# A change to a kernel

A Trainium2 kernel in raw Bass. Each change is traced through the code before it is run; then its result is given, and at the end why.

## The inputs

From the reference program:

~~~python
kernel_name = 'mk_perceiver_d1_seqx_r8_a9fd08'
~~~

The reference program's inputs, by name, type and shape:

~~~text
x: float32 [16, 64, 128]
ctx_1024: float32 [16, 1601, 128]
mask_BxSxS2_if1: int32 [16, 64, 1601]
L0_xattn_Wq: float32 [128, 128]
L0_xattn_bq: float32 [128]
L0_xattn_Wk: float32 [128, 128]
L0_xattn_bk: float32 [128]
L0_xattn_Wv: float32 [128, 128]
L0_xattn_bv: float32 [128]
L0_xattn_Wo: float32 [128, 128]
L0_xattn_bo: float32 [128]
L0_attn_Wq: float32 [1024, 128]
L0_attn_Wk: float32 [1024, 128]
L0_attn_Wv: float32 [1024, 128]
L0_attn_Wo: float32 [128, 1024]
L0_attn_rel_bias: float32 [32, 16]
L0_ffn_router_w: float32 [128, 8]
L0_ffn_router_b: float32 [8]
L0_ffn_w1: float32 [8, 128, 512]
L0_ffn_b1: float32 [8, 512]
L0_ffn_w2: float32 [8, 512, 128]
L0_ffn_b2: float32 [8, 128]
~~~

## The kernel

This version passes the check below. Parts that the changes do not touch are left out, as marked.

~~~python
from contextlib import ExitStack
import concourse.bass as bass
from concourse import mybir
F32 = mybir.dt.float32
F32R = mybir.dt.float32r
BF16 = mybir.dt.bfloat16
I32 = mybir.dt.int32
U32 = mybir.dt.uint32
ALU = mybir.AluOpType
ACT = mybir.ActivationFunctionType
AX = mybir.AxisListType
P = 128
B, SQ, D, SK = 16, 64, 128, 1601
NH, DK = 16, 8
NG = 4
KS = 96
NT = -(-SK // P)
TAIL = SK - (NT - 1) * P
SKP = SK + SK % 2
CH = 4
CW = [512, 512, 512, TAIL]
NJ = 8
UNITS = CH * NJ
TOK = B * SQ
NTT = TOK // P
EPS = 1e-5
MASKED = -10000.0
MARK = -125.0 * 2.0 ** 60
MARK_TO_MASKED = 80.0 * 2.0 ** -60
CHUNK_STEPS = {0: (1, 3, 0), 1: (1, 3, 1), 2: (1, 3, 2), 3: (2, 0, 0), 4: (2, 0, 1), 5: (2, 0, 2),
               6: (2, 1, 0), 7: (2, 1, 1), 8: (2, 1, 2), 10: (2, 2, 0), 11: (2, 2, 1), 12: (2, 2, 2)}
UNIT_SLOTS = [2, 3, 3, 3, 3, 2, 4, 4, 4, 4, 0, 0, 0]
UNIT_AT = [sum(UNIT_SLOTS[:t]) for t in range(NT)]
MAX_SLOT = 10
RELOC = 2 * 6 * 16
def tile_rows(t):
    return P if t < NT - 1 else TAIL
def cross_attention(nc, io, keep):
    ou, xall, cst, ones = keep.ou, keep.x, keep.constants, keep.ones
    ctxb, ctail, mraw = keep.context, keep.tail, keep.mask_raw
    with ExitStack() as ctx:
        def sb(name, shape, dt=F32):
            return ctx.enter_context(nc.sbuf_tensor(name, shape, dt))
        def sem(name):
            return ctx.enter_context(nc.semaphore(name))
        kst = [sb(f"key_stack{i}", [KS + 2, NG, SKP], F32R) for i in range(2)]
        vx = sb("values", [P, 2, NT, 2 * P])
        st_hi = sb("keys_hi", [P, SK], F32R)
        st_lo = sb("keys_lo", [P, SK], F32R)
        ctxT = sb("context_T", [P, 2, 512])
        probs = sb("probs", [P, 2, 1024])
        q1 = [sb(f"q_pass1_{i}", [KS, 1024], F32R) for i in range(2)]
        q2 = [sb(f"q_pass2_{i}", [KS + 2, 1024], F32R) for i in range(2)]
        qr = sb("q_roles", [P, NG, TOK])
        a1 = [sb(f"mark_pass1_{i}", [P, SK], BF16) for i in range(2)]
        a2 = [sb(f"mark_pass2_{i}", [SQ, SK], BF16) for i in range(2)]
        sjunk = sb("masked_scores_junk", [P, 2, 512], BF16)
        mx = sb("chunk_max", [P, 2, NJ, CH])
        mxr = sb("row_max", [P, NJ])
        asum = sb("mark_sum", [P, 2])
        flr = sb("max_floor", [P, 2])
        negm = sb("neg_max", [P, NJ])
        mh = sb("neg_max_hi_lo", [P, 2 * NJ])
        mrow = sb("neg_max_rows", [2 * NJ, 2, P])
        flag = sb("any_masked", [1, 2], I32)
        xn = sb("x_normed", [P, NTT, D])
        ajunk = xn[:, :, :].rearrange("p t d -> p (t d)").bitcast(BF16)[:, 0:SK]
        xnT = sb("x_normed_T", [P, TOK])
        bst = sb("ln_stats", [P, NTT, 6])
# ... lines 70 to 82 left out
        s2 = [ctx.enter_context(nc.psum_tensor(f"scores{i}", [P, 1024], F32)) for i in range(2)]
        s1 = [ctx.enter_context(nc.psum_tensor(f"scores_rows{i}", [P, 512], F32)) for i in range(2)]
        po = ctx.enter_context(nc.psum_tensor("out_acc", [P, 512], F32))
        pc = ctx.enter_context(nc.psum_tensor("chunk", [P, 512], F32))
        const_landed = sem("const_landed")
        x_landed = sem("x_landed")
        w_landed = sem("w_landed")
        kvw_landed = sem("kvw_landed")
        ctx_landed = [sem(f"ctx_landed{i}") for i in range(2)]
        mask_landed = sem("mask_landed")
        mark_ready = sem("mark_ready")
        mark2_ready = sem("mark2_ready")
        q1_ready = sem("q1_ready")
        q2_ready = sem("q2_ready")
        reloc_landed = [sem(f"reloc_landed{i}") for i in range(2)]
        negmax_landed = sem("negmax_landed")
        tp_ready = sem("tp_ready")
        ctxT_copied = sem("ctxT_copied")
        kproj_ready = sem("kproj_ready")
        khi_ready = sem("khi_ready")
        klo_ready = sem("klo_ready")
        vproj_ready = sem("vproj_ready")
        v_copied = sem("v_copied")
        unit_ready = sem("unit_ready")
        unit_done = sem("unit_done")
        marksum_ready = sem("marksum_ready")
        max_chain = sem("max_chain")
        negmax_ready = sem("negmax_ready")
        negmax_rows = sem("negmax_rows")
        negmax_copied = sem("negmax_copied")
        scores_ready = sem("scores_ready")
        exp_done = sem("exp_done")
        pv_done = sem("pv_done")
# ... lines 116 to 132 left out
        def one(ap, b):
            return ap[b] if isinstance(b, int) else ap[bass.ds(b, 1)].squeeze(0)
        @block.sync
        def _(sp):
            sp.dma_start(xall[:, :, :], io["x"].rearrange("b s d -> (b s) d").rearrange("(t p) d -> p t d", p=P)).then_inc(x_landed, 16)
            sp.dma_start(cst[:, :], io["constants"]).then_inc(const_landed, 16)
            def load_ctx(b, par):
                src = one(io["ctx"], b)
                if not (isinstance(b, int) and b < 2):
                    sp.wait_ge(tp_ready, CH * (b - 1))
                sp.dma_start(ctxb[:, par, :, :, :].rearrange("p c j d -> p c (j d)"),
                             src[0:3 * 512, :].rearrange("(c p j) d -> p c (j d)", p=P, j=4)).then_inc(ctx_landed[par], 16)
                sp.dma_start(ctail[:, par, :], src[3 * 512:SK, :]).then_inc(ctx_landed[par], 16)
            def load_mask(b):
                if not (isinstance(b, int) and b < 1):
                    sp.wait_ge(mark_ready, b)
                for r in range(2):
                    sp.dma_start(mraw[SQ * r:SQ * r + SQ, :], one(io["mask"], b)).then_inc(mask_landed, 16)
            def relocate(b, par, half, roles=(0, 1, 2)):
                sp.wait_ge(klo_ready, CH * b + 2 * (half + 1))
                lo, hi = (0, 1024) if half == 0 else (1024, SK)
                if half == 0 and not (isinstance(b, int) and b < 2):
                    sp.wait_ge(scores_ready, NT * (b - 2) + 8)
                for role in roles:
                    src = (st_hi, st_lo, st_hi)[role]
                    for g in range(NG):
                        sp.dma_start(kst[par][32 * role:32 * role + 32, g, lo:hi].bitcast(F32),
                                     src[32 * g:32 * g + 32, lo:hi].bitcast(F32)).then_inc(reloc_landed[half], 16)
            def send_negmax(b, par):
                sp.wait_ge(negmax_copied, b + 1)
                sp.wait_ge(q2_ready, b + 1)
                for r in range(2):
                    sp.dma_start(q2[par][KS + r:KS + r + 1, :].rearrange("p (k c) -> p k c", c=P).bitcast(F32),
                                 mrow[NJ * r:NJ * r + NJ, par, :]).then_inc(negmax_landed, 16)
            load_ctx(0, 0)
            sp.dma_start(wk[:, :], io["Wk"]).then_inc(kvw_landed, 16)
            sp.dma_start(wv[:, :], io["Wv"]).then_inc(kvw_landed, 16)
            sp.dma_start(bk[:, :], io["bk"].rearrange("(p a) -> p a", a=1)).then_inc(kvw_landed, 16)
            sp.dma_start(wq[:, :], io["Wq"]).then_inc(w_landed, 16)
            with nc.allow_non_contiguous_dma(reason="a bias of 128 values"):
                for r in range(3):
                    sp.dma_start(bqr[32 * r:32 * r + 32, :], io["bq"].rearrange("(g c) -> c g", c=32)).then_inc(w_landed, 16)
            load_mask(0)
            load_ctx(1, 1)
            relocate(0, 0, 0)
            relocate(0, 0, 1)
            load_mask(1)
            relocate(1, 1, 0, (0, 1))
            send_negmax(0, 0)
            relocate(1, 1, 0, (2,))
            def batch(b, par, chunks, pass1):
                if chunks:
                    load_ctx(b + 2, par)
                    load_mask(b + 2)
                if pass1:
                    relocate(b + 1, 1 - par, 1)
                if chunks:
                    relocate(b + 2, par, 0, (0, 1))
                if pass1:
                    send_negmax(b + 1, 1 - par)
                if chunks:
                    relocate(b + 2, par, 0, (2,))
            with sp.Fori(0, B // 2 - 1) as i:
                batch(2 * i, 0, True, True)
                batch(2 * i + 1, 1, True, True)
            batch(B - 2, 0, False, True)
            sp.wait_ge(tp_ready, CH * B)
            keep.weights.load(sp, io)
            sp.wait_ge(mark_ready, B)
            keep.weights.load_rest(sp, io)
        @block.gpsimd
        def _(pool):
            for k in range(2):
                pool.memset(kst[k][KS:KS + 2, :, :].bitcast(F32), 1.0).then_inc(ones_ready, 1)
            pool.wait_ge(ones_ready, 2)
            pool.memset(vx[:, 1, :, :], 0.0).then_inc(ones_ready, 1)
            pool.wait_ge(ones_ready, 3)
            for k in range(2):
                pool.memset(kst[k][0:KS, :, SK:SKP].bitcast(F32), 0.0).then_inc(ones_ready, 1)
            pool.memset(vx[:, 1, :, :].rearrange("p t (h e) -> p (t h) e", e=16)[:, :, DK:DK + 1], 1.0).then_inc(init_done, 1)
            pool.wait_ge(ones_ready, 5)
            def spread(dst, b, ready):
                out = dst[0:KS, :].rearrange("p (g h q) -> p g h q", g=NG, h=4)
                for h in range(4):
                    op = pool.tensor_tensor(out[:, :, h, :], qr[0:KS, :, b * SQ:(b + 1) * SQ] if isinstance(b, int)
                                            else qr[0:KS, :, bass.ds(b * SQ, SQ)],
                                            bd[:, h:h + 1].unsqueeze(1).to_broadcast([KS, NG, SQ]), ALU.mult)
                op.then_inc(ready, 1)
            def marks(b, par):
                if not (isinstance(b, int) and b < 2):
                    pool.wait_ge(unit_done, UNITS * (b - 1))
                pool.wait_ge(mask_landed, 32 * (b + 1))
                pool.sem_inc(pool_passed, 1)
                pool.tensor_scalar(a1[par][:, :], mraw[:, :], 0, MARK, ALU.is_le, ALU.mult).then_inc(mark_ready, 1)
            def marks2(b, par):
                pool.wait_ge(mark_ready, b + 1)
                pool.sem_inc(pool_passed, 1)
                pool.tensor_copy(a2[par][:, :], a1[par][0:SQ, :]).then_inc(mark2_ready, 1)
            marks(0, 0)
            pool.wait_ge(const_landed, 16)
            pool.wait_ge(qr_ready, NG)
            spread(q1[0], 0, q1_ready)
            spread(q2[0], 0, q2_ready)
            marks2(0, 0)
            spread(q1[1], 1, q1_ready)
            marks(1, 1)
            spread(q2[1], 1, q2_ready)
            marks2(1, 1)
            def batch(b, par):
                pool.wait_ge(unit_ready, UNITS * (b + 1))
                pool.sem_inc(pool_passed, 1)
                spread(q1[par], b + 2, q1_ready)
                marks(b + 2, par)
                pool.wait_ge(scores_ready, NT * (b + 1))
                pool.sem_inc(pool_passed, 1)
                spread(q2[par], b + 2, q2_ready)
                marks2(b + 2, par)
            with pool.Fori(0, B // 2 - 1) as i:
                batch(2 * i, 0)
                batch(2 * i + 1, 1)
        @block.scalar
        def _(act):
# ... lines 255 to 259 left out
            def chunk_copy(b, par, c, step, pc=pc):
                q = CH * b + c
                w = CW[c]
                if step == 0:
                    act.wait_ge(tp_ready, q + 1)
                    if c < 3:
                        nc.scalar.activation(ctxT[:, c % 2, :].rearrange("d (p j) -> d j p", j=4),
                                             pc[:, :].rearrange("d (j p) -> d j p", j=4), ACT.Copy).then_inc(ctxT_copied, 1)
                    else:
                        nc.scalar.activation(ctxT[:, c % 2, 0:w], pc[:, 0:w], ACT.Copy).then_inc(ctxT_copied, 1)
                elif step == 1:
                    act.wait_ge(kproj_ready, q + 1)
                    if not (isinstance(b, int) and b < 1):
                        act.wait_ge(reloc_landed[c // 2], RELOC * b)
                    nc.scalar.activation(st_hi[:, 512 * c:512 * c + w], pc[:, 0:w], ACT.Identity, bias=bk[:, 0:1]).then_inc(khi_ready, 1)
                else:
                    act.wait_ge(vproj_ready, q + 1)
                    if not (isinstance(b, int) and b < 2):
                        act.wait_ge(pv_done, NT * (b - 2) + min(4 * c + 3, NT - 1) + 3)
                    n = 4 if c < 3 else 1
                    r = P if c < 3 else TAIL
                    nc.scalar.activation(vx[0:r, par, 4 * c:4 * c + n, :].rearrange("p t (h e) -> p t h e", e=16)[:, :, :, 0:DK],
                                         pc[0:r, 0:n * P].rearrange("p (t h d) -> p t h d", t=n, d=DK), ACT.Copy).then_inc(v_copied, 1)
            def exp(b, par, t):
                s = NT * b + t
                k = (NT * par + t) % 2
                r = tile_rows(t)
                act.wait_ge(scores_ready, s + 1)
                act.wait_ge(pv_done, s + 1)
                nc.scalar.activation(probs[0:r, k, :], s2[k][0:r, :], ACT.Exp).then_inc(exp_done, 1)
            def mark_sum(b, par):
                act.wait_ge(mark_ready, b + 1)
                nc.scalar.activation(ajunk[:, :], a1[par][:, :], ACT.Identity, accum_out=asum[:, par:par + 1]).then_inc(marksum_ready, 1)
            def query_hi(g):
                act.wait_ge(qp_ready, g + 1)
                nc.scalar.activation(qr[0:KS, g, :].bitcast(F32R), s2[(g + 1) % 2][0:KS, :], ACT.Identity,
                                     bias=bqr[:, g:g + 1]).then_inc(qhi_ready, 1)
# ... lines 297 to 299 left out
            for c in (0, 2):
                for k in (c, c + 1):
                    chunk_copy(0, 0, k, 0, (pc, po)[k % 2])
                if c == 2:
                    query_hi(0)
                    query_hi(1)
                for step in (1, 2):
                    for k in (c, c + 1):
                        chunk_copy(0, 0, k, step, (pc, po)[k % 2])
            query_hi(2)
            query_hi(3)
            act.wait_ge(xnT_ready, 1)
            mark_sum(0, 0)
            for c in range(3):
                for step in range(3):
                    chunk_copy(1, 1, c, step)
            def batch(b, par, chunks, pass1):
                for t in range(NT):
                    ahead, c, step = CHUNK_STEPS.get(t - 1, (9, 0, 0))
                    if (ahead == 1 and pass1) or (ahead == 2 and chunks):
                        chunk_copy(b + ahead, (par + ahead) % 2, c, step)
                    exp(b, par, t)
                    if t == 3 and pass1:
                        mark_sum(b + 1, 1 - par)
                if chunks:
                    ahead, c, step = CHUNK_STEPS[NT - 1]
                    chunk_copy(b + ahead, par, c, step)
            with act.Fori(0, B // 2 - 1) as i:
                batch(2 * i, 0, True, True)
                batch(2 * i + 1, 1, True, True)
            batch(B - 2, 0, False, True)
            batch(B - 1, 1, False, False)
        @block.tensor
        def _(pe):
            def turn_tokens():
                for n in range(NTT):
                    pe.wait_ge(xn_ready, n + 1)
                    last = nc.tensor.transpose(s2[0][:, P * n:P * n + P], xn[:, n, :], ident)
                last.then_inc(xnT_ready, 1)
            def query(g):
                pe.wait_ge(xnT_copied, 1)
                if g >= 2:
                    pe.wait_ge(qr_ready, g - 1)
                for n in range(2):
                    last = nc.tensor.matmul(s2[(g + 1) % 2][0:KS, 512 * n:512 * n + 512], wqr[:, g, :, :].rearrange("p r c -> p (r c)"),
                                            xnT[:, 512 * n:512 * n + 512], start=True, stop=True)
                last.then_inc(qp_ready, 1)
            def chunk(b, par, c, step, pc=pc):
                q = CH * b + c
                w = CW[c]
                if step == 0:
                    if c == 0:
                        pe.wait_ge(ctx_landed[par], 16 * (b - par) + 32)
                    if not isinstance(b, int) or b > 0:
                        pe.wait_ge(v_copied, q)
                    elif c >= 2:
                        pe.wait_ge(v_copied, c - 1)
                    for j in range(4 if c < 3 else 1):
                        last = (nc.tensor.transpose(pc[:, P * j:P * j + P], ctxb[:, par, c, j, :], ident) if c < 3 else
                                nc.tensor.transpose(pc[:, 0:TAIL], ctail[:, par, :], ident[0:TAIL, 0:TAIL]))
                    last.then_inc(tp_ready, 1)
                elif step == 1:
                    pe.wait_ge(ctxT_copied, q + 1)
                    nc.tensor.matmul(pc[:, 0:w], wk[:, :], ctxT[:, c % 2, 0:w], start=True, stop=True).then_inc(kproj_ready, 1)
                else:
                    pe.wait_ge(klo_ready, q + 1)
                    for j in range(4 if c < 3 else 1):
                        r = P if c < 3 else TAIL
                        last = nc.tensor.matmul(pc[0:r, P * j:P * j + P], ctxT[:, c % 2, P * j:P * j + r], wv[:, :], start=True, stop=True)
                    last.then_inc(vproj_ready, 1)
            def unit(b, par, k):
                c, j = divmod(k, NJ)
                u = UNITS * b + k
                if k == 0:
                    pe.wait_ge(q1_ready, b + 1)
                if k in (0, 2 * NJ):
                    pe.wait_ge(reloc_landed[c // 2], RELOC * (b + 1))
                if not (isinstance(b, int) and u < 2):
                    pe.wait_ge(unit_done, u - 1)
                w = CW[c] + CW[c] % 2
                nc.tensor.matmul(s1[k % 2][:, 0:w], q1[par][0:KS, P * j:P * j + P],
                                 kst[par][0:KS, j // 2, 512 * c:512 * c + w], start=True, stop=True).then_inc(unit_ready, 1)
            def max_rows(b, par):
                pe.wait_ge(negmax_ready, b + 1)
                nc.tensor.transpose(s1[0][0:2 * NJ, 0:P], mh[:, :], ident)
                nc.tensor.matmul(s1[0][0:1, P:P + 1], asum[:, par:par + 1], ones[:, :], start=True, stop=True).then_inc(negmax_rows, 1)
            def score_rows(par, t, p0, p1, first):
                k = (NT * par + t) % 2
                r = tile_rows(t)
                for g in range(NG):
                    last = nc.tensor.matmul(s2[k][0:r, 256 * g:256 * g + 256], kst[par][p0:p1, g, P * t:P * t + r],
                                            q2[par][p0:p1, 256 * g:256 * g + 256], start=first and g % 2 == 0, stop=True,
                                            skip_group_check=True)
                return last
            def mark_scores(par, t):
                k = (NT * par + t) % 2
                r = tile_rows(t)
                for f in range(3):
                    for n in range(2):
                        nc.tensor.matmul(s2[k][0:r, 512 * n:512 * n + 512], a2[par][:, P * t:P * t + r],
                                         mrhs[:, f, :, :].rearrange("p h q -> p (h q)"), start=False, stop=True, skip_group_check=True)
            def scores(b, par, t, masked):
                if t == 0:
                    pe.wait_ge(negmax_landed, 32 * (b + 1))
                pe.wait_ge(exp_done, NT * b + t + 1)
                with pe.If(masked > 0):
                    score_rows(par, t, 0, KS, True)
                    mark_scores(par, t)
                    score_rows(par, t, KS, KS + 2, False).then_inc(scores_ready, 1)
                with pe.Else():
                    score_rows(par, t, 0, KS + 2, True).then_inc(scores_ready, 1)
            def pv(b, par, t, half):
                s = NT * b + t
                k = (NT * par + t) % 2
                r = tile_rows(t)
                if half == 0:
                    pe.wait_ge(exp_done, s + 3)
                    if t == 0:
                        pe.wait_ge(out_bank_free, b + 1)
                for c in range(4):
                    j = 4 * half + c
                    last = nc.tensor.matmul(po[32 * c:32 * c + 32, P * half:P * half + P], vx[0:r, par, t, 32 * j:32 * j + 32],
                                            probs[0:r, k, P * j:P * j + P], start=(t == 0 and half == 0), stop=(t == NT - 1), skip_group_check=True)
                if half == 1:
                    last.then_inc(pv_done, 1)
            pe.wait_ge(const_landed, 16)
# ... lines 426 to 430 left out
            for c in (0, 2):
                for k in (c, c + 1):
                    chunk(0, 0, k, 0, (pc, po)[k % 2])
                if c == 2:
                    query(0)
                    query(1)
                for step in (1, 2):
                    for k in (c, c + 1):
                        chunk(0, 0, k, step, (pc, po)[k % 2])
                if c == 0:
                    turn_tokens()
            query(2)
            query(3)
            for n in range(9):
                chunk(1, 1, n // 3, n % 3)
                for k in range(4 * n, min(4 * n + 4, UNITS)):
                    unit(0, 0, k)
            max_rows(0, 0)
            def batch(b, par, chunks, pass1):
                pe.wait_ge(negmax_copied, b + 1)
                pe.wait_ge(mark2_ready, b + 1)
                pe.sem_inc(pe_passed, 1)
                masked = pe.value_load(flag[0:1, par:par + 1], min_val=0, max_val=1)
                for t in range(NT):
                    scores(b, par, t, masked)
                    fill = list(range(UNIT_AT[t], UNIT_AT[t] + UNIT_SLOTS[t])) if pass1 else []
                    for half in range(2):
                        if fill:
                            unit(b + 1, 1 - par, fill.pop(0))
                        if t > 0:
                            pv(b, par, t - 1, half)
                    if len(fill) > 1:
                        unit(b + 1, 1 - par, fill.pop(0))
                    ahead, c, step = CHUNK_STEPS.get(t, (9, 0, 0))
                    if (ahead == 1 and pass1) or (ahead == 2 and chunks):
                        chunk(b + ahead, (par + ahead) % 2, c, step)
                    for k in fill:
                        unit(b + 1, 1 - par, k)
                    if t == MAX_SLOT and pass1:
                        max_rows(b + 1, 1 - par)
                pv(b, par, NT - 1, 0)
                pv(b, par, NT - 1, 1)
            with pe.Fori(0, B // 2 - 1) as i:
                batch(2 * i, 0, True, True)
                batch(2 * i + 1, 1, True, True)
            batch(B - 2, 0, False, True)
            batch(B - 1, 1, False, False)
        @block.vector
        def _(dve):
            seq = [0]
            def link(op):
                seq[0] += 1
                op.then_inc(dve_seq, 1)
                dve.wait_ge(dve_seq, seq[0])
# ... lines 485 to 507 left out
            dve.wait_ge(const_landed, 16)
            for f, w in enumerate((1.0, -1.0, MARK_TO_MASKED)):
                nc.vector.tensor_scalar(mrhs[:, f, :, :], ident[0:SQ, 0:SQ].unsqueeze(1).to_broadcast([SQ, 8, SQ]), w, None, ALU.mult)
            def query_lo(g):
                dve.wait_ge(qhi_ready, g + 1)
                nc.vector.scalar_tensor_tensor(out=qr[64:96, g, :], in0=s2[(g + 1) % 2][64:96, :], scalar=bqr[64:96, g:g + 1],
                                               in1=qr[64:96, g, :], op0=ALU.add, op1=ALU.subtract).then_inc(qr_ready, 1)
            def key_lo(b, c, pc=pc):
                q = CH * b + c
                w = CW[c]
                dve.wait_ge(khi_ready, q + 1)
                nc.vector.scalar_tensor_tensor(out=st_lo[:, 512 * c:512 * c + w], in0=pc[:, 0:w], scalar=bk[:, 0:1],
                                               in1=st_hi[:, 512 * c:512 * c + w].bitcast(F32), op0=ALU.add,
                                               op1=ALU.subtract).then_inc(klo_ready, 1)
            def unit(b, par, k):
                c, j = divmod(k, NJ)
                if k == 0:
                    dve.wait_ge(mark_ready, b + 1)
                dve.wait_ge(unit_ready, UNITS * b + k + 1)
                dve.sem_inc(dve_passed, 1)
                nc.vector.tensor_tensor_reduce(out=sjunk[:, k % 2, 0:CW[c]], in0=s1[k % 2][:, 0:CW[c]], in1=a1[par][:, 512 * c:512 * c + CW[c]],
                                               scale=1.0, scalar=-3.0e38, op0=ALU.add, op1=ALU.max,
                                               accum_out=mx[:, par, j, c:c + 1]).then_inc(unit_done, 1)
            def find_max(b, par):
                n = 5 * b
                def then(op, k):
                    op.then_inc(max_chain, 1)
                    dve.wait_ge(max_chain, n + k)
                dve.wait_ge(marksum_ready, b + 1)
                nc.vector.tensor_scalar(flr[:, 0:1], asum[:, par:par + 1], 0.0, -3.0e38, ALU.is_equal, ALU.mult).then_inc(max_chain, 1)
                dve.wait_ge(unit_done, UNITS * (b + 1))
                nc.vector.tensor_reduce(mxr[:, :], mx[:, par, :, :], axis=AX.X, op=ALU.max).then_inc(max_chain, 1)
                dve.wait_ge(max_chain, n + 2)
                then(nc.vector.tensor_scalar(flr[:, 1:2], flr[:, 0:1], MASKED, None, ALU.add), 3)
                then(nc.vector.tensor_scalar(negm[:, :], mxr[:, :], flr[:, 1:2], -1.0, ALU.max, ALU.mult), 4)
                then(nc.vector.tensor_copy(mh[:, 0:NJ].bitcast(F32R), negm[:, :]), 5)
                nc.vector.tensor_tensor(mh[:, NJ:2 * NJ].bitcast(F32R), negm[:, :], mh[:, 0:NJ], ALU.subtract).then_inc(negmax_ready, 1)
            def copy_max(b, par):
                dve.wait_ge(negmax_rows, b + 1)
                nc.vector.tensor_copy(mrow[:, par, :], s1[0][0:2 * NJ, 0:P])
                nc.vector.tensor_scalar(flag[0:1, par:par + 1], s1[0][0:1, P:P + 1], 0.0, None, ALU.is_lt).then_inc(negmax_copied, 1)
            key_lo(0, 0, pc)
            key_lo(0, 1, po)
            dve.wait_ge(xnT_ready, 1)
            nc.vector.tensor_copy(xnT[:, :], s2[0][:, :]).then_inc(xnT_copied, 1)
            query_lo(0)
            query_lo(1)
            key_lo(0, 2, pc)
            key_lo(0, 3, po)
            query_lo(2)
            query_lo(3)
            for n in range(9):
                if n % 3 == 2:
                    key_lo(1, n // 3)
                for k in range(4 * n, min(4 * n + 4, UNITS)):
                    unit(0, 0, k)
            find_max(0, 0)
            copy_max(0, 0)
            def batch(pair, par, chunks, pass1):
                b = 2 * pair + par
                for t in range(NT):
                    fill = list(range(UNIT_AT[t], UNIT_AT[t] + UNIT_SLOTS[t])) if pass1 else []
                    if fill:
                        unit(b + 1, 1 - par, fill.pop(0))
                    ahead, c, step = CHUNK_STEPS.get(t - 1, (9, 0, 0))
                    if step == 1 and ((ahead == 1 and pass1) or (ahead == 2 and chunks)):
                        key_lo(b + ahead, c)
                    for k in fill:
                        unit(b + 1, 1 - par, k)
                    if t == MAX_SLOT - 1 and pass1:
                        find_max(b + 1, 1 - par)
                    if t == MAX_SLOT + 1 and pass1:
                        copy_max(b + 1, 1 - par)
                dve.wait_ge(pv_done, NT * (b + 1) + 2)
                nc.vector.tensor_copy(ou[:, pair, :, par, :] if isinstance(b, int) else ou[:, bass.ds(pair, 1), :, par, :].squeeze(1),
                                      po[:, 0:2 * P].rearrange("p (k q) -> p k q", q=SQ)).then_inc(out_bank_free, 1)
            with dve.Fori(0, B // 2 - 1) as i:
                batch(i, 0, True, True)
                batch(i, 1, True, True)
            batch(B // 2 - 1, 0, False, True)
            batch(B // 2 - 1, 1, False, False)
KVH, DH = 4, 64
GA = 4
NE, NHID = 8, 512
HC = NHID // P
NBKT = 32
FAR = -1.0e30
def self_attention(nc, io, keep):
# ... lines 596 to 598 left out
    with ExitStack() as ctx:
        def sb(name, shape, dt=F32):
            return ctx.enter_context(nc.sbuf_tensor(name, shape, dt))
        def sem(name):
            return ctx.enter_context(nc.semaphore(name))
# ... lines 604 to 630 left out
        wide = [ctx.enter_context(nc.psum_tensor(f"bank_pair{i}", [P, 1024], F32)) for i in range(2)]
        ps = [None] * 4 + [ctx.enter_context(nc.psum_tensor(f"bank{i}", [P, 512], F32)) for i in range(4, 8)]
        def half_bank(k):
            return wide[k // 2][:, 512 * (k % 2):512 * (k % 2) + 512]
        dve_seq = sem("attn_dve_seq")
        pool_seq = sem("attn_pool_seq")
# ... lines 637 to 674 left out
        def _(sp):
            sp.wait_ge(rel_copied, 1)
            for h in range(KVH):
                row = rel[h:h + 1, :]
                sp.dma_start(bias_rev[:, h, :], bass.AP(row.tensor, row.offset, [row.ap[0], [1, SQ], [1, SQ]])).then_inc(rev_landed, 16)
# ... lines 680 to 696 left out
        def _(act):
            for m in range(NTT // 2):
# ... lines 699 to 704 left out
                if m == 2:
                    act.wait_ge(wT_ready, 1)
                    for k in range(4):
                        op = nc.scalar.activation(wT[:, k, :], (wide[0][:, 0:256], wide[0][:, 256:512], wide[0][:, 512:768], wide[0][:, 768:1024])[k],
                                                  ACT.Copy, scale=0.25 if k in (1, 2) else 1.0)
                    op.then_inc(wT_copied, 1)
            for th in range(2):
# ... lines 712 to 726 left out
        def _(pe):
            pe.wait_ge(rbm_ready, 1)
            nc.tensor.matmul(ps[7][0:KVH, 0:2 * SQ - 1], rbm[:, :], weights.onehot, start=True, stop=True).then_inc(rel_ready, 1)
            def turn(m):
                if m >= 2:
                    pe.wait_ge(o_normed, m - 1)
                for n in range(2):
                    for k in range(4):
                        last = nc.tensor.transpose(wide[m % 2][:, 512 * n + P * k:512 * n + P * k + P],
                                                   ou[:, 2 * m + n, k, :, :].rearrange("p b q -> p (b q)"), ident)
                last.then_inc(o_turned, 1)
            def turn_back(m):
                pe.wait_ge(o_normed, m + 1)
                if m >= 2:
                    pe.wait_ge(oT_copied, m - 1)
                for n in range(2):
                    last = nc.tensor.transpose(ps[4 + m % 2][:, P * n:P * n + P], on[:, 2 * m + n, :], ident)
                last.then_inc(oT_ready, 1)
            def project(m):
                pe.wait_ge(oT_copied, m + 1)
                if m == 0:
                    pe.wait_ge(weights.landed, 16 * weights.count)
                if m == 1:
                    pe.wait_ge(rel_copied, 1)
                if m >= 2:
                    pe.wait_ge(x1_ready, m - 1)
                for n in range(2):
                    last = nc.tensor.matmul(ps[6 + m % 2][:, P * n:P * n + P], oT[:, m % 2, n, :], weights.out1, start=True, stop=True)
                last.then_inc(y1_ready, 1)
            def turn_tokens(hf):
                for n in range(4):
                    pe.wait_ge(xn_ready, 4 * hf + n + 1)
                    last = nc.tensor.transpose(half_bank(2 + hf)[:, P * n:P * n + P], xn[:, 4 * hf + n, :], ident)
                last.then_inc(xnT_ready, 1)
# ... lines 761 to 783 left out
            def project_tokens(th):
                pe.wait_ge(xnT_copied, th + 1)
                for k in range(4):
                    if th == 0 and k == 1:
                        pe.wait_ge(far_set, 2)
                    if th == 0 and k == 2:
                        pe.wait_ge(x1_ready, NTT // 2)
                    if th == 1:
# ... lines 792 to 804 left out
            def scores(n):
                pe.wait_ge(proj_copied, 4 + 2 * (n % 2) + 2 if n < 2 else 8)
                if n == 0:
                    pe.wait_ge(proj_copied, 8)
                if n >= 2:
                    pe.wait_ge(s_biased, n - 1)
                for h in range(KVH):
                    r = DH * (h % 2)
                    last = nc.tensor.matmul(ps[4 + 2 * (n % 2) + h % 2][:, P * (h // 2):P * (h // 2) + P], qT[r:r + DH, h // 2, P * n:P * n + P],
                                            kT[r:r + DH, h // 2, P * n:P * n + P], start=True, stop=True)
                last.then_inc(s_ready, 1)
            def turn_probs(n):
                pe.wait_ge(p_ready, n + 1)
                if n >= 2:
                    pe.wait_ge(pT_copied, n - 1)
                elif n == 0:
                    pe.wait_ge(v_copied, NTT // 2)
                for h in range(KVH):
                    last = nc.tensor.transpose(half_bank(n % 2)[:, P * h:P * h + P], pn[:, n % 2, h, :], ident)
                last.then_inc(pT_ready, 1)
            def attend(n):
                pe.wait_ge(pT_copied, n + 1)
                if n >= 2:
                    pe.wait_ge(keep.x2_ready, n - 1)
                for h in range(KVH):
                    r = DH * (h % 2)
                    last = nc.tensor.matmul(half_bank(2 + n % 2)[r:r + DH, P * (h // 2):P * (h // 2) + P], va[:, n, DH * h:DH * h + DH],
                                            prT[:, n % 2, P * h:P * h + P], start=True, stop=True, skip_group_check=True)
                last.then_inc(ao_ready, 1)
            def project_out(n):
                pe.wait_ge(ao_copied, n + 1)
                for h in range(2):
                    last = nc.tensor.matmul(half_bank(2 + n % 2)[:, 256:256 + P], aoT[:, n % 2, P * h:P * h + P], wT[:, 3, P * h:P * h + P],
                                            start=(h == 0), stop=(h == 1), skip_group_check=True)
                last.then_inc(y2_ready, 1)
# ... lines 840 to 851 left out
            def link(op):
                seq[0] += 1
                op.then_inc(dve_seq, 1)
                dve.wait_ge(dve_seq, seq[0])
# ... lines 856 to 876 left out
            def residual(m):
                dve.wait_ge(y1_ready, m + 1)
                if m == 0:
                    dve.wait_ge(bo_added, 1)
                nc.vector.tensor_tensor(x[:, 2 * m:2 * m + 2, :], x[:, 2 * m:2 * m + 2, :],
                                        ps[6 + m % 2][:, 0:2 * P].rearrange("p (n d) -> p n d", n=2), ALU.add).then_inc(x1_ready, 1)
            def statistics(hf):
                dve.wait_ge(x1_ready, 2 * hf + 2)
                for n in range(4 * hf, 4 * hf + 4):
                    last = nc.vector.bn_stats(bst[:, n, :], x[:, n, :])
                link(last)
                for n in range(4 * hf, 4 * hf + 4):
                    last = nc.vector.bn_aggr(bag[:, n, :], bst[:, n, :])
                last.then_inc(var_ready, 1)
            def norm(hf):
                dve.wait_ge(std_ready, hf + 1)
                h = 4 * hf
                link(nc.vector.reciprocal(rstd[:, h:h + 4], rstd[:, h:h + 4]))
                for n in range(h, h + 4):
                    nc.vector.tensor_scalar(xn[:, n, :], x[:, n, :], bag[:, n, 0:1], rstd[:, n:n + 1], ALU.subtract, ALU.mult).then_inc(xn_ready, 1)
# ... lines 897 to 917 left out
            def copy_values(m):
                dve.wait_ge(v_ready, m + 1)
                nc.vector.tensor_copy(va[:, 2 * m:2 * m + 2, :].rearrange("p n c -> p (n c)"), half_bank(m % 2)).then_inc(v_copied, 1)
# ... lines 921 to 945 left out
def experts(nc, io, keep):
# ... lines 947 to 949 left out
    with ExitStack() as ctx:
        def sb(name, shape, dt=F32):
            return ctx.enter_context(nc.sbuf_tensor(name, shape, dt))
        def sem(name):
            return ctx.enter_context(nc.semaphore(name))
# ... lines 955 to 977 left out
        ps = [ctx.enter_context(nc.psum_tensor(f"moe_bank{i}", [P, 512], F32)) for i in range(8)]
# ... lines 979 to 1005 left out
        def _(sp):
            def load(e, par):
                w1_d, w2_d = (io[k][e] if isinstance(e, int) else io[k][bass.ds(e, 1)].squeeze(0) for k in ("w1", "w2"))
                if not isinstance(e, int):
                    sp.wait_ge(h_ready, 8 * (e - 1))
                sp.dma_start(w1[:, par, :], w1_d).then_inc(w1_landed[par], 16)
                if not isinstance(e, int):
                    sp.wait_ge(y_ready, 2 * (e - 1))
                sp.dma_start(w2[:, par, :, :], w2_d.rearrange("(c p) n -> p c n", p=P)).then_inc(w2_landed[par], 16)
# ... lines 1015 to 1029 left out
        def _(pool):
            pool.iota(iota[:, :], pattern=[[1, NE]], base=0, channel_multiplier=0,
                      allow_small_or_imprecise_dtypes=True).then_inc(iota_ready, 1)
        @block.scalar
        def _(act):
# ... lines 1035 to 1041 left out
            def relu(e, par):
                for k in range(8):
                    c, th = divmod(k, 2)
                    col = b1[:, HC * e + c:HC * e + c + 1] if isinstance(e, int) else b1[:, bass.ds(HC * e + c, 1)]
                    if k == 0 and not (isinstance(e, int) and e < 2):
                        act.wait_ge(y_ready, 2 * (e - 1))
                    act.wait_ge(h_ready, 8 * e + k + 1)
                    act.sem_inc(act_passed, 1)
                    nc.scalar.activation(hT[:, par, c, 512 * th:512 * th + 512], ps[k % 4][:, :], ACT.Relu, bias=col).then_inc(h_copied, 1)
# ... lines 1051 to 1056 left out
        def _(pe):
# ... lines 1058 to 1067 left out
            def hidden(e, par):
                pe.wait_ge(w1_landed[par], 8 * (e - par) + 16)
                for k in range(8):
                    c, th = divmod(k, 2)
                    if not (isinstance(e, int) and 8 * e + k < 4):
                        pe.wait_ge(h_copied, 8 * e + k - 3)
                    nc.tensor.matmul(ps[k % 4][:, :], w1[:, par, P * c:P * c + P], xnT[:, 512 * th:512 * th + 512], start=True, stop=True).then_inc(h_ready, 1)
            def combine(e, par):
                pe.wait_ge(w2_landed[par], 8 * (e - par) + 16)
                pe.wait_ge(h_copied, 8 * e + 8)
                for g in range(2):
                    if not (isinstance(e, int) and e == 0):
                        pe.wait_ge(y_added, 2 * e + g)
                    for n in range(4 * g, 4 * g + 4):
                        for c in range(HC):
                            last = nc.tensor.matmul(ps[6 + g][:, P * (n % 4):P * (n % 4) + P], hT[:, par, c, P * n:P * n + P],
                                                    w2[:, par, c, :], start=(c == 0), stop=(c == HC - 1))
                    last.then_inc(y_ready, 1)
# ... lines 1086 to 1104 left out
        def _(dve):
            seq = [0]
            def link(op):
                seq[0] += 1
                op.then_inc(dve_seq, 1)
                dve.wait_ge(dve_seq, seq[0])
# ... lines 1111 to 1157 left out
            def add(e):
                for g in range(2):
                    dve.wait_ge(y_ready, 2 * e + g + 1)
                    if not (isinstance(e, int) and e == 0):
                        dve.wait_ge(y_added, 2 * e + g)
                    for n in range(4 * g, 4 * g + 4):
                        col = gate[:, n, e:e + 1] if isinstance(e, int) else gate[:, n, bass.ds(e, 1)]
                        op = nc.vector.scalar_tensor_tensor(out=x[:, n, :], in0=ps[6 + g][:, P * (n % 4):P * (n % 4) + P], scalar=col,
                                                            in1=x[:, n, :], op0=ALU.mult, op1=ALU.add)
                    op.then_inc(y_added, 1)
# ... lines 1168 to 1172 left out
class AttentionWeights:
# ... lines 1174 to 1186 left out
    def load(self, sp, io):
        for k, name in enumerate(("aWq", "aWk", "aWv")):
            sp.dma_start(self.qkv[:, k, :, :].rearrange("r g (h m) -> r (g h) m", h=2),
                         io[name].rearrange("(b r) m -> r b m", r=P)).then_inc(self.landed, 16)
        sp.dma_start(self.onehot, io["bucket_onehot"]).then_inc(self.landed, 16)
    def load_rest(self, sp, io):
        sp.dma_start(self.o.rearrange("p g c -> p (g c)"), io["aWo"]).then_inc(self.landed, 16)
        sp.dma_start(self.out1, io["Wo"]).then_inc(self.landed, 16)
        sp.dma_start(self.bv, io["bv"].unsqueeze(0).to_broadcast([P, P])).then_inc(self.landed, 16)
        sp.dma_start(self.bo, io["bo"].unsqueeze(0).to_broadcast([P, P])).then_inc(self.landed, 16)
        sp.dma_start(self.flip, io["flip"]).then_inc(self.landed, 16)
        sp.dma_start(self.rel_bias, io["rel_bias"]).then_inc(self.landed, 16)
def perceiver_program(nc, io):
    keep = Kept()
    with ExitStack() as ctx:
        def sb(name, shape, dt=F32):
            return ctx.enter_context(nc.sbuf_tensor(name, shape, dt))
# ... lines 1204 to 1208 left out
        keep.tail = sb("context_tail", [TAIL, 2, D])
        keep.mask_raw = sb("mask_raw", [P, SK], I32)
        keep.x2_ready = ctx.enter_context(nc.semaphore("x2_ready"))
        keep.weights = AttentionWeights(keep.context, keep.tail, keep.mask_raw, ctx.enter_context(nc.semaphore("attn_w_landed")))
# ... lines 1213 to 1224 left out
    half, exact = NBKT // 2, NBKT // 4
# ... lines 1226 to 1232 left out
_INS = {"x": "x", "ctx_1024": "ctx", "mask_BxSxS2_if1": "mask", "L0_xattn_Wq": "Wq", "L0_xattn_bq": "bq",
# ... lines 1234 to 1237 left out
def kernel(**inputs):
# ... lines 1239 to 1243 left out
    for name, short in _INS.items():
        arrays[f"in_{name}"] = a = _np.ascontiguousarray(inputs[name])
        io[short] = nc.dram_tensor(f"in_{name}", a.shape, mybir.dt.from_np(a.dtype), kind="ExternalInput").ap()
    for name, a in shape_constants().items():
        arrays[f"shape_{name}"] = a
        io[name] = nc.dram_tensor(f"shape_{name}", a.shape, mybir.dt.from_np(a.dtype), kind="ExternalInput").ap()
    io["out"] = nc.dram_tensor("out", (B, SQ, D), F32, kind="ExternalOutput").ap()
# ... lines 1251 to 1254 left out
~~~

## The check

Each version is built for the chip and then run in the instruction-level simulator with its race detector on. The run must end, and the outputs must be finite and agree with the reference within bounds. A version can fail by a data race, a semaphore race, a deadlock, NaN or inf, wrong values, a read of memory that it has not written, or a refusal by the build. The simulator fills memory that was never written with NaN and refuses most reads of bytes that still belong to an earlier tile.

## Change 1, to the kernel above

~~~diff
--- before.py
+++ after.py
@@ -29,10 +29,18 @@
 MARK_TO_MASKED = 80.0 * 2.0 ** -60
 CHUNK_STEPS = {0: (1, 3, 0), 1: (1, 3, 1), 2: (1, 3, 2), 3: (2, 0, 0), 4: (2, 0, 1), 5: (2, 0, 2),
                6: (2, 1, 0), 7: (2, 1, 1), 8: (2, 1, 2), 10: (2, 2, 0), 11: (2, 2, 1), 12: (2, 2, 2)}
-UNIT_SLOTS = [2, 3, 3, 3, 3, 2, 4, 4, 4, 4, 0, 0, 0]
-UNIT_AT = [sum(UNIT_SLOTS[:t]) for t in range(NT)]
+UNIT_SLOTS = [1, 2, 1, 2, 1, 1, 3, 3, 4, 6]
+AHEAD_SLOTS = [2, 3, 3]
 MAX_SLOT = 10
-RELOC = 2 * 6 * 16
+PART = [0, 1, 2, 2]
+RELOC = 12 * 16
+def slot_units(t, pass1, chunks):
+    n = len(UNIT_SLOTS)
+    if t < n:
+        first = NJ + sum(UNIT_SLOTS[:t])
+        return [(1, first + k) for k in range(UNIT_SLOTS[t])] if pass1 else []
+    first = sum(AHEAD_SLOTS[:t - n])
+    return [(2, first + k) for k in range(AHEAD_SLOTS[t - n])] if chunks else []
 def tile_rows(t):
     return P if t < NT - 1 else TAIL
 def cross_attention(nc, io, keep):
@@ -94,7 +102,7 @@
         mark2_ready = sem("mark2_ready")
         q1_ready = sem("q1_ready")
         q2_ready = sem("q2_ready")
-        reloc_landed = [sem(f"reloc_landed{i}") for i in range(2)]
+        reloc_landed = [sem(f"reloc_landed{i}") for i in range(3)]
         negmax_landed = sem("negmax_landed")
         tp_ready = sem("tp_ready")
         ctxT_copied = sem("ctxT_copied")
@@ -148,16 +156,16 @@
                     sp.wait_ge(mark_ready, b)
                 for r in range(2):
                     sp.dma_start(mraw[SQ * r:SQ * r + SQ, :], one(io["mask"], b)).then_inc(mask_landed, 16)
-            def relocate(b, par, half, roles=(0, 1, 2)):
-                sp.wait_ge(klo_ready, CH * b + 2 * (half + 1))
-                lo, hi = (0, 1024) if half == 0 else (1024, SK)
-                if half == 0 and not (isinstance(b, int) and b < 2):
-                    sp.wait_ge(scores_ready, NT * (b - 2) + 8)
-                for role in roles:
-                    src = (st_hi, st_lo, st_hi)[role]
+            def relocate(b, par, part):
+                chunks = [c for c in range(CH) if PART[c] == part]
+                sp.wait_ge(klo_ready, CH * b + chunks[-1] + 1)
+                if part < 2 and not (isinstance(b, int) and b < 2):
+                    sp.wait_ge(scores_ready, NT * (b - 2) + 4 * part + 4)
+                cols = slice(512 * chunks[0], 512 * chunks[-1] + CW[chunks[-1]])
+                for role, src in enumerate((st_hi, st_lo, st_hi)):
                     for g in range(NG):
-                        sp.dma_start(kst[par][32 * role:32 * role + 32, g, lo:hi].bitcast(F32),
-                                     src[32 * g:32 * g + 32, lo:hi].bitcast(F32)).then_inc(reloc_landed[half], 16)
+                        sp.dma_start(kst[par][32 * role:32 * role + 32, g, cols].bitcast(F32),
+                                     src[32 * g:32 * g + 32, cols].bitcast(F32)).then_inc(reloc_landed[part], 16)
             def send_negmax(b, par):
                 sp.wait_ge(negmax_copied, b + 1)
                 sp.wait_ge(q2_ready, b + 1)
@@ -177,21 +185,21 @@
             relocate(0, 0, 0)
             relocate(0, 0, 1)
             load_mask(1)
-            relocate(1, 1, 0, (0, 1))
+            relocate(0, 0, 2)
+            relocate(1, 1, 0)
+            relocate(1, 1, 1)
             send_negmax(0, 0)
-            relocate(1, 1, 0, (2,))
             def batch(b, par, chunks, pass1):
                 if chunks:
                     load_ctx(b + 2, par)
                     load_mask(b + 2)
                 if pass1:
-                    relocate(b + 1, 1 - par, 1)
+                    relocate(b + 1, 1 - par, 2)
                 if chunks:
-                    relocate(b + 2, par, 0, (0, 1))
+                    relocate(b + 2, par, 0)
+                    relocate(b + 2, par, 1)
                 if pass1:
                     send_negmax(b + 1, 1 - par)
-                if chunks:
-                    relocate(b + 2, par, 0, (2,))
             with sp.Fori(0, B // 2 - 1) as i:
                 batch(2 * i, 0, True, True)
                 batch(2 * i + 1, 1, True, True)
@@ -229,13 +237,13 @@
                 pool.sem_inc(pool_passed, 1)
                 pool.tensor_copy(a2[par][:, :], a1[par][0:SQ, :]).then_inc(mark2_ready, 1)
             marks(0, 0)
+            marks2(0, 0)
+            marks(1, 1)
             pool.wait_ge(const_landed, 16)
             pool.wait_ge(qr_ready, NG)
             spread(q1[0], 0, q1_ready)
             spread(q2[0], 0, q2_ready)
-            marks2(0, 0)
             spread(q1[1], 1, q1_ready)
-            marks(1, 1)
             spread(q2[1], 1, q2_ready)
             marks2(1, 1)
             def batch(b, par):
@@ -270,7 +278,7 @@
                 elif step == 1:
                     act.wait_ge(kproj_ready, q + 1)
                     if not (isinstance(b, int) and b < 1):
-                        act.wait_ge(reloc_landed[c // 2], RELOC * b)
+                        act.wait_ge(reloc_landed[PART[c]], RELOC * b)
                     nc.scalar.activation(st_hi[:, 512 * c:512 * c + w], pc[:, 0:w], ACT.Identity, bias=bk[:, 0:1]).then_inc(khi_ready, 1)
                 else:
                     act.wait_ge(vproj_ready, q + 1)
@@ -372,15 +380,19 @@
                 u = UNITS * b + k
                 if k == 0:
                     pe.wait_ge(q1_ready, b + 1)
-                if k in (0, 2 * NJ):
-                    pe.wait_ge(reloc_landed[c // 2], RELOC * (b + 1))
+                if j == 0:
+                    pe.wait_ge(reloc_landed[PART[c]], RELOC * (b + 1))
+                if k == (0 if isinstance(b, int) else AHEAD_SLOTS[0]) and not (isinstance(b, int) and b == 0):
+                    pe.wait_ge(negmax_copied, b)
                 if not (isinstance(b, int) and u < 2):
                     pe.wait_ge(unit_done, u - 1)
                 w = CW[c] + CW[c] % 2
                 nc.tensor.matmul(s1[k % 2][:, 0:w], q1[par][0:KS, P * j:P * j + P],
                                  kst[par][0:KS, j // 2, 512 * c:512 * c + w], start=True, stop=True).then_inc(unit_ready, 1)
-            def max_rows(b, par):
+            def max_rows(b, par, ahead):
                 pe.wait_ge(negmax_ready, b + 1)
+                if ahead:
+                    pe.wait_ge(unit_done, UNITS * (b + 1) + AHEAD_SLOTS[0] - 1)
                 nc.tensor.transpose(s1[0][0:2 * NJ, 0:P], mh[:, :], ident)
                 nc.tensor.matmul(s1[0][0:1, P:P + 1], asum[:, par:par + 1], ones[:, :], start=True, stop=True).then_inc(negmax_rows, 1)
             def score_rows(par, t, p0, p1, first):
@@ -445,7 +457,9 @@
                 chunk(1, 1, n // 3, n % 3)
                 for k in range(4 * n, min(4 * n + 4, UNITS)):
                     unit(0, 0, k)
-            max_rows(0, 0)
+            max_rows(0, 0, False)
+            for k in range(NJ):
+                unit(1, 1, k)
             def batch(b, par, chunks, pass1):
                 pe.wait_ge(negmax_copied, b + 1)
                 pe.wait_ge(mark2_ready, b + 1)
@@ -453,21 +467,20 @@
                 masked = pe.value_load(flag[0:1, par:par + 1], min_val=0, max_val=1)
                 for t in range(NT):
                     scores(b, par, t, masked)
-                    fill = list(range(UNIT_AT[t], UNIT_AT[t] + UNIT_SLOTS[t])) if pass1 else []
+                    fill = slot_units(t, pass1, chunks)
                     for half in range(2):
                         if fill:
-                            unit(b + 1, 1 - par, fill.pop(0))
+                            ahead, k = fill.pop(0)
+                            unit(b + ahead, (par + ahead) % 2, k)
                         if t > 0:
                             pv(b, par, t - 1, half)
-                    if len(fill) > 1:
-                        unit(b + 1, 1 - par, fill.pop(0))
+                    for ahead, k in fill:
+                        unit(b + ahead, (par + ahead) % 2, k)
                     ahead, c, step = CHUNK_STEPS.get(t, (9, 0, 0))
                     if (ahead == 1 and pass1) or (ahead == 2 and chunks):
                         chunk(b + ahead, (par + ahead) % 2, c, step)
-                    for k in fill:
-                        unit(b + 1, 1 - par, k)
                     if t == MAX_SLOT and pass1:
-                        max_rows(b + 1, 1 - par)
+                        max_rows(b + 1, 1 - par, chunks)
                 pv(b, par, NT - 1, 0)
                 pv(b, par, NT - 1, 1)
             with pe.Fori(0, B // 2 - 1) as i:
@@ -563,21 +576,23 @@
                     unit(0, 0, k)
             find_max(0, 0)
             copy_max(0, 0)
+            for k in range(NJ):
+                unit(1, 1, k)
+            def lower_keys(b, t, chunks, pass1):
+                ahead, c, step = CHUNK_STEPS.get(t - 1, (9, 0, 0))
+                if step == 1 and ((ahead == 1 and pass1) or (ahead == 2 and chunks)):
+                    key_lo(b + ahead, c)
             def batch(pair, par, chunks, pass1):
                 b = 2 * pair + par
                 for t in range(NT):
-                    fill = list(range(UNIT_AT[t], UNIT_AT[t] + UNIT_SLOTS[t])) if pass1 else []
-                    if fill:
-                        unit(b + 1, 1 - par, fill.pop(0))
-                    ahead, c, step = CHUNK_STEPS.get(t - 1, (9, 0, 0))
-                    if step == 1 and ((ahead == 1 and pass1) or (ahead == 2 and chunks)):
-                        key_lo(b + ahead, c)
-                    for k in fill:
-                        unit(b + 1, 1 - par, k)
+                    if t == MAX_SLOT + 1 and pass1:
+                        copy_max(b + 1, 1 - par)
+                    for n, (ahead, k) in enumerate(slot_units(t, pass1, chunks)):
+                        if n == 1:
+                            lower_keys(b, t, chunks, pass1)
+                        unit(b + ahead, (par + ahead) % 2, k)
                     if t == MAX_SLOT - 1 and pass1:
                         find_max(b + 1, 1 - par)
-                    if t == MAX_SLOT + 1 and pass1:
-                        copy_max(b + 1, 1 - par)
                 dve.wait_ge(pv_done, NT * (b + 1) + 2)
                 nc.vector.tensor_copy(ou[:, pair, :, par, :] if isinstance(b, int) else ou[:, bass.ds(pair, 1), :, par, :].squeeze(1),
                                       po[:, 0:2 * P].rearrange("p (k q) -> p k q", q=SQ)).then_inc(out_bank_free, 1)
~~~

### Trace

1. Hunks in order.
- Constants: `UNIT_SLOTS` becomes ten entries, `AHEAD_SLOTS` three; `PART` and `slot_units` are new, `RELOC` is still 192, `UNIT_AT` goes.
- `reloc_landed`: three semaphores instead of two.
- `relocate`: parts (chunk 0, chunk 1, chunks 2 and 3), all three roles at once; touches `kst`, `st_hi`, `st_lo`, `klo_ready`, `scores_ready`.
- SP prologue and `batch`: new order of `relocate` calls.
- Pool prologue: `marks2(0, 0)` and `marks(1, 1)` move ahead of the spreads.
- ScalarE `chunk_copy` step 1: waits `reloc_landed[PART[c]]`.
- TensorE `unit`: waits at every `j == 0`, plus a `negmax_copied` wait; `max_rows` gains a `unit_done` wait; eight units of batch 1 in the prologue; new slot order.
- VectorE: eight units of batch 1 in the prologue, `lower_keys`, a new slot loop, `copy_max` moved to the head of its slot.

2. Slot table. `UNIT_SLOTS` sums to 1+2+1+2+1+1+3+3+4+6 = 24, and `first = NJ + ...` starts at 8, so slots 0 to 9 give units 8..31 of b+1. `AHEAD_SLOTS` sums to 8, so slots 10, 11, 12 give units 0,1 / 2,3,4 / 5,6,7 of b+2. The prologue supplies units 0..7 of batch 1. Every unit occurs once, and both engines take the same list. Consistent.

3. Relocation counts. Part 0 covers chunk 0 and issues 3 roles x 4 groups = 12 DMAs, each +16, hence 192. Part 2 covers columns 1024 to 1536+65 = 1601, again 12 DMAs. `RELOC * (b + 1)` asks for all increments issued for that part so far. Could a later batch's increments fill an earlier wait? `st_hi` for b is written only after `act.wait_ge(reloc_landed[PART[c]], RELOC * b)`, and `relocate` of b needs the `klo_ready` that follows it, so batches do not mix on one semaphore.

4. Overwriting `kst`. Parts 0 and 1 wait `scores_ready` at NT*(b-2)+4 and +8, the number of key tiles up to the end of those columns. Part 2 has no such wait, but the step-0 chunk 3 transpose of b+1 sits in TensorE's slot 0 of batch b, behind `scores(b, ..., 0)`. That waits `exp_done`, which in ScalarE's order follows all of batch b-1's exps, and these followed its scores. The `klo_ready` wait carries this to SP.

5. Pool move. `marks(1, 1)` now precedes `pool.wait_ge(qr_ready, NG)`. It needs `mask_landed` 64, so `load_mask(1)`, which follows `relocate(0, 0, 0)` and `relocate(0, 0, 1)`, needing `klo_ready` 1 and 2. Those come from `key_lo(0, 0, pc)` and `key_lo(0, 1, po)`, ahead of every query step on VectorE. `load_mask(1)` itself waits `mark_ready` 1, given by `marks(0, 0)`. No cycle, and the read of `mraw` precedes its overwrite.

6. `s1[0]` in the prologue. `max_rows(0, 0, False)` writes bank `s1[0]`; does `unit(1, 1, 0)` overwrite it before `copy_max(0, 0)` reads it? For integer b = 1 and k = 0 the code runs `pe.wait_ge(negmax_copied, b)`, value 1, raised by the last op of `copy_max`. Unit 1 uses `s1[1]` behind `unit_done` 32. Ordered, as VectorE's earlier read of `s1[0]` and the flag read share one in-order queue with the signal on the later one; the Trainium skill states VectorE's queue is strict FIFO.

7. `s1[0]` in the loop. At slot 10 units 0 and 1 of b+2 run, then `max_rows(b + 1, 1 - par, True)` waits `unit_done` 32(b+2)+1, so unit 0 has been read from `s1[0]`. Unit 2 is next into `s1[0]`, and `AHEAD_SLOTS[0]` = 2 makes it wait `negmax_copied` b+2. VectorE runs `copy_max(b + 1, ...)` before its slot-11 units, so this wait can be met.

8. VectorE's `lower_keys` placement. `lower_keys(b, t, chunks, pass1)` is called only under `if n == 1:`, so a slot with fewer than two units never calls it. Which slots need it? `CHUNK_STEPS.get(t - 1)` has step 1 at keys 1, 4, 7, 11, so t = 2, 5, 8, 12. Lengths: slot 2 has `UNIT_SLOTS[2]` = 1, slot 5 has 1, slot 8 has 4, slot 12 has 3. Thus `key_lo(b+1, 3)` at t = 2 and `key_lo(b+2, 0)` at t = 5 are never emitted. The old code called `key_lo` outside any unit loop, so nothing else replaces them.

9. First trip, b = 0. Before the loop `klo_ready` counts four calls for batch 0 and three for batch 1 (`key_lo(1, 0..2)`): 7.
- TensorE slot 0: scores, unit 8, then `chunk(1, 1, 3, 0)`, whose `v_copied` 7 is met. Slot 1: units 9, 10, then step 1 after `ctxT_copied` 8. Slot 2: unit 11, `pv` of tile 1, then `chunk(1, 1, 3, 2)` with q = 7, which runs `pe.wait_ge(klo_ready, q + 1)`, value 8.
- VectorE slot 2: unit 11 only, no `key_lo`. Slot 3: unit 12 waits `unit_ready` 32+12+1 = 45, an instruction TensorE issues only in slot 3.
- ScalarE at t = 3 runs `chunk_copy` step 2, waiting `vproj_ready` 8, which TensorE has not issued.
- SP stops in `relocate(1, 1, 2)` on `klo_ready` 4+3+1 = 8.
The next emitted `key_lo` is at t = 8, beyond unit 12. Nobody can raise `klo_ready` from 7 to 8.

10. Does anything fail or block before that? `relocate(1, 1, 0)` and `(1, 1, 1)` wait `klo_ready` 5 and 6, met in the prologue. `send_negmax(0, 0)` waits `negmax_copied` 1 and `q2_ready` 1, and neither depends on the loop. `unit(1, 1, 0)` waits `q1_ready` 2 and `reloc_landed[0]` 384, both supplied before the loop. Unit 8 waits `reloc_landed[1]` 384, supplied by `relocate(1, 1, 1)`. `value_load` follows `negmax_copied` 1 and `mark2_ready` 1. Thus slot 2 of batch 0 is reached.

11. Weighing. The printed orderings of `s1`, `kst`, `st_hi` and `mraw` hold, so no race was found ahead of the stall. The missing `key_lo` calls are certain on every schedule, because slot lengths are fixed in Python. The expected result is a deadlock in the first loop trip, with TensorE on `klo_ready` 8, VectorE on `unit_ready` 45, ScalarE on `vproj_ready` 8 and SP on `klo_ready` 8.

Verdict before the run: it deadlocks (chance of passing: 2 in 100).

### Result

The version deadlocked.

~~~text
DeadlockException: Deadlock detected!
simulate(): machine quiescent with 9 timeline(s) still parked — deadlock:
  Core 0: PE waits for DVE, DVE waits for PE.
  The program has branches, so an instruction said to be still to come may never run.
  Core 0: PE is stuck at I-1229 (Matmult, kernel.py:376): klo_ready (Sem121) is 7 and must be >= 8. DVE I-3637 (TensorScalarPtr, kernel.py:532) would add 1, but comes 44 instructions after I-3578, where DVE is stuck; 3 more instructions would add to it.
  Core 0: DVE is stuck at I-3578 (EventSemaphore, just before kernel.py:541): unit_ready (Sem124) is 44 and must be >= 45. PE I-1134 (Matmult, kernel.py:390) adds 1 on each pass of its loop, and PE is stuck in that loop at I-1229; 87 more instructions would add to it.
  Core 0: SP is stuck at I-173 (DMACopy, kernel.py:167): klo_ready (Sem121) is 7 and must be >= 8. DVE I-3637 (TensorScalarPtr, kernel.py:532) would add 1, but comes 44 instructions after I-3578, where DVE is stuck; 3 more instructions would add to it.
  Core 0: ACT is stuck at I-5514 (FusedRegOps, just before kernel.py:289): vproj_ready (Sem122) is 7 and must be >= 8. PE I-1229 (Matmult, kernel.py:376) would add 1, but PE is stuck at it; 8 more instructions would add to it.
  Core 0: PL is stuck at I-416 (EventSemaphore, just before kernel.py:225): scores_ready (Sem131) is 3 and must be >= 13. PE I-1119 (Matmult, kernel.py:402) adds 1 on each pass of its loop, and PE is stuck in that loop at I-1229; 103 more instructions would add to it.
~~~

## Trying a fix

Step 8 found it: slots 2 and 5 hold one unit, so `if n == 1:` skips `lower_keys`. Hence `klo_ready` 7 under PE and SP, `unit_ready` 44 under DVE, `vproj_ready` 7 under ACT. Calling it after the loop for short slots restores both `key_lo` calls.

~~~diff
--- before.py
+++ after.py
@@ -588,8 +588,11 @@
                     if t == MAX_SLOT + 1 and pass1:
                         copy_max(b + 1, 1 - par)
-                    for n, (ahead, k) in enumerate(slot_units(t, pass1, chunks)):
+                    units = slot_units(t, pass1, chunks)
+                    for n, (ahead, k) in enumerate(units):
                         if n == 1:
                             lower_keys(b, t, chunks, pass1)
                         unit(b + ahead, (par + ahead) % 2, k)
+                    if len(units) < 2:
+                        lower_keys(b, t, chunks, pass1)
                     if t == MAX_SLOT - 1 and pass1:
                         find_max(b + 1, 1 - par)
~~~

Every slot now calls `lower_keys` exactly once, so `klo_ready` rises four times per batch. In slots 2 and 5 the call follows the only unit, and its `khi_ready` depends on TensorE's preceding slot, so no cycle arises; slots 8 and 12 keep their order. The remaining risk is a fault beyond the old stall, chiefly in the units of b+2 around `max_rows` and the relocation waits, whose orderings hold on reading. A pass is likely. Chance of passing: 91 in 100.

The patched version passed the check.

The run confirms that the patched version ends with correct outputs and no race reported; it was not run on a chip. The patch cures the fault: it restores the two missing `key_lo` calls and adds no wait but the one for `khi_ready` that each call makes. It gives up no part of the change. `UNIT_SLOTS` could be mended instead, with two units in slots 2 and 5 and the sum kept at 24, but no run tried that.

## Why change 1 failed

The rule is that a wait hangs unless its value has been reached already or increments that can still execute reach it. It follows from how semaphores join engines with separate instruction streams.

The earlier kernel called `key_lo` between its two unit blocks, whatever the slot length, so a slot of one unit could not lose it.

A chip would hang too, since the increment due in slot 2 is absent from the program and the next one comes on VectorE behind the wait where it is parked; not run there.

The trace in hindsight. Step 8 decided it, and step 9 holds too.

Step 4 has a false support: `exp_done` in `scores(b, ..., 0)` "follows all of batch b-1's exps". The wait is for NT*b + 1. `pv` waits s + 3 for the exp of tile s, which implies two initial increments, likely in left-out lines, so only exps up to tile NT*b - 2 are covered; the last exp of b-1 is not. The conclusion still holds, since TensorE matmuls complete in program order, as the Trainium skill's page "TensorE: Matmul & The Clock Gate" states, so `tp_ready` follows batch b-1's scores.

The failing run confirms that the prologue and slots 0 and 1 get through. It did not reach the loop orderings of step 7. The patched version reaches them with the slot tables of the change untouched, and passes.

To carry over. When per-slot work moves inside a loop over a variable-length list at a fixed index, check every slot whose list is shorter than that index requires, and count the increments that the other engines still wait for.
